# A change to a kernel

A Trainium2 kernel in raw Bass. Each change is traced through the code before it is run; then its result is given, and at the end why.

## The inputs

From the reference program:

~~~python
kernel_name = 'mk_dlrm_tower_d1_rec_r8_547c8e'
~~~

The reference program's inputs, by name, type and shape:

~~~text
r_bottom_output: float32 [512, 128]
ids: int32 [512, 26]
tbl_0: float32 [125000, 128]
tbl_1: float32 [1000, 128]
tbl_2: float32 [1000, 128]
tbl_3: float32 [12500, 128]
tbl_4: float32 [1000, 128]
tbl_5: float32 [12500, 128]
tbl_6: float32 [12500, 128]
tbl_7: float32 [12500, 128]
tbl_8: float32 [1250, 128]
tbl_9: float32 [12500, 128]
tbl_10: float32 [12500, 128]
tbl_11: float32 [12500, 128]
tbl_12: float32 [1250, 128]
tbl_13: float32 [1250, 128]
tbl_14: float32 [12500, 128]
tbl_15: float32 [1250, 128]
tbl_16: float32 [1000, 128]
tbl_17: float32 [1000, 128]
tbl_18: float32 [1000, 128]
tbl_19: float32 [1250, 128]
tbl_20: float32 [1000, 128]
tbl_21: float32 [1000, 128]
tbl_22: float32 [1250, 128]
tbl_23: float32 [1250, 128]
tbl_24: float32 [1000, 128]
tbl_25: float32 [1000, 128]
W_top1: float32 [479, 512]
b_top1: float32 [512]
W_top2: float32 [512, 256]
b_top2: float32 [256]
W_top3: float32 [256, 1]
~~~

## The kernel

This version passes the check below.

~~~python
from contextlib import ExitStack
import concourse.bass as bass
from concourse import mybir
F32 = mybir.dt.float32
F32R = mybir.dt.float32r
I32 = mybir.dt.int32
ALU = mybir.AluOpType
ACT = mybir.ActivationFunctionType
B = 512
D = 128
TABLES = 26
NF = TABLES + 1
LANES = 128
TILES = B // LANES
Q = 4
QP = 32
U = LANES // Q
LOOKED_UP = [1, 2, 4, 16, 17, 18, 20, 21, 24, 25]
NL = len(LOOKED_UP)
GATHERED = [i for i in range(TABLES) if i not in LOOKED_UP]
NG = len(GATHERED)
SLOTS = [0] + [i + 1 for i in GATHERED + LOOKED_UP]
GROUP = 4
GROUPS = [range(a, min(a + GROUP, NG + 1)) for a in range(1, NG + 1, GROUP)]
TURNS = len(GROUPS)
ROWS = 1000
KP = 125
KC = ROWS // KP
HALF = KC // 2
SPREAD = 112
DELTAS = NF // 2
ZG = 9
ZC = NF // ZG
ZK = ZG * DELTAS
H1, H2 = 512, 256
M1, M2 = H1 // 128, H2 // 128
UNIT = 16
UNITS = U // UNIT
BANKS = 4
WARM_UP = 14
OH_RING = 3
HL_RING = 2
RAW_RING = 3
ID_RING = 4
def slot_of(j):
    return 1 + NG + j
def work_order():
    order = []
    behind = {1: (0, 0), 2: (0, 1), 3: (0, 2), 4: (0, 3), 6: (1, 0), 7: (1, 1), 8: (1, 2)}
    for j in range(NL):
        order += [("compare", j, 0), ("look", j, 0)]
        if j in behind:
            order.append(("turn", *behind[j]))
    order += [("gram", 0, 0), ("turn", 1, 3), ("gram", 0, 1), ("gram", 1, 0), ("turn", 2, 0), ("pairs", 0, 0),
              ("gram", 1, 1), ("l1", 0, 0), ("l1", 0, 1), ("turn", 2, 1), ("turn", 2, 2), ("l2", 0, 0), ("l2", 0, 1),
              ("pairs", 1, 0), ("turn", 2, 3), ("l3", 0, 0), ("gram", 2, 0), ("turn", 3, 0), ("gram", 2, 1),
              ("l1", 1, 0), ("l1", 1, 1), ("turn", 3, 1), ("pairs", 2, 0), ("l2", 1, 0), ("l2", 1, 1),
              ("turn", 3, 2), ("l3", 1, 0), ("turn", 3, 3), ("gram", 3, 0), ("gram", 3, 1),
              ("l1", 2, 0), ("l1", 2, 1), ("pairs", 3, 0), ("l2", 2, 0), ("l2", 2, 1), ("l1", 3, 0), ("l1", 3, 1),
              ("l3", 2, 0), ("l2", 3, 0), ("l2", 3, 1), ("l3", 3, 0)]
    return order
ORDER = work_order()
USES = [use for use in ORDER if use[0] not in ("compare", "gram")]
def bank(step, i, part=0):
    return USES.index((step, i, part)) % BANKS
def turn_count(t, g):
    return TURNS * t + g + 1
def tower(nc, bottom, ids, ids_t, tables, w1, b1, w2, b2, w3, out):
    ctx = ExitStack()
    with ctx:
        def sb(name, shape, dt=F32):
            return ctx.enter_context(nc.sbuf_tensor(name, shape, dt))
        def sem(name):
            return ctx.enter_context(nc.semaphore(name))
        ids_sb = sb("ids_sb", [128, TILES * TABLES], I32)
        bot = sb("bot", [128, B])
        rows = sb("rows", [128, TILES, NG, D])
        emb = sb("emb", [128, TILES, LANES, QP])
        gram = sb("gram", [128, 2, NF, U])
        pairs = sb("pairs", [128, NF - 1 + DELTAS, QP])
        z = sb("z", [128, NF * DELTAS])
        zt = sb("zt", [ZK, 2, ZC, LANES])
        h1 = sb("h1", [128, 2, M1, LANES])
        h2 = sb("h2", [128, 2, M2, LANES])
        y = sb("y", [1, B])
        raw = sb("raw", [KP, RAW_RING, KC * D])
        hi = sb("hi", [KP, HL_RING, KC * D], F32R)
        lo = sb("lo", [KP, HL_RING, KC * D], F32R)
        ids_b = sb("ids_b", [128, ID_RING, B], I32)
        onehot = sb("onehot", [KP, OH_RING, HALF, B], F32R)
        row_i = sb("row_i", [KP, KC], I32)
        row_f = sb("row_f", [KP, KC])
        ident = sb("ident", [128, 128])
        w1z = sb("w1z", [ZK, ZC, H1])
        w1b = sb("w1b", [128, H1])
        w2_sb = sb("w2_sb", [128, M1, H2])
        w3_sb = sb("w3_sb", [128, M2])
        b1_sb = sb("b1_sb", [128, M1])
        b2_sb = sb("b2_sb", [128, M2])
        ring = ctx.enter_context(nc.psum_tensor("ring", [128, BANKS, 512], F32))
        gps = ctx.enter_context(nc.psum_tensor("gps", [128, 2 * UNITS, 512], F32))
        ids_in = sem("ids_in")
        bot_in = sem("bot_in")
        w_in = sem("w_in")
        first_raw_in = sem("first_raw_in")
        raw_in = [sem(f"raw_in{k}") for k in range(RAW_RING)]
        idb_in = [sem(f"idb_in{k}") for k in range(ID_RING)]
        rows_in = [[sem(f"rows_in{t}_{g}") for g in range(TURNS)] for t in range(TILES)]
        out_done = sem("out_done")
        ident_set = sem("ident_set")
        ones_set = sem("ones_set")
        pad_set = sem("pad_set")
        row_set = sem("row_set")
        row_ready = sem("row_ready")
        hi_ready = sem("hi_ready")
        lo_ready = sem("lo_ready")
        oh_ready = sem("oh_ready")
        oh_used = sem("oh_used")
        turned = sem("turned")
        emb_look = sem("emb_look")
        emb_bot = sem("emb_bot")
        emb_turned = sem("emb_turned")
        gram_done = sem("gram_done")
        cut_act = sem("cut_act")
        cut_dve = sem("cut_dve")
        pairs_ready = sem("pairs_ready")
        z_ready = sem("z_ready")
        pairs_done = sem("pairs_done")
        zt_ready = sem("zt_ready")
        l1_done = sem("l1_done")
        h1_act = sem("h1_act")
        h1_dve = sem("h1_dve")
        l2_done = sem("l2_done")
        h2_act = sem("h2_act")
        h2_dve = sem("h2_dve")
        l3_done = sem("l3_done")
        y_ready = sem("y_ready")
        block = ctx.enter_context(nc.Block())
        @block.sync
        def _(sp):
            def load_ids(j):
                if j >= ID_RING:
                    sp.wait_ge(oh_ready, 2 * (j - ID_RING + 1))
                sp.dma_start(ids_b[:, j % ID_RING, :],
                             ids_t[j:j + 1, :].broadcast_to([128, B])).then_inc(idb_in[j % ID_RING], 16)
            def load_rows(j, c0, c1, landed):
                table = tables[LOOKED_UP[j]].rearrange("(p k) d -> p (k d)", k=KC)
                for p0, p1 in ((0, SPREAD), (SPREAD, KP)):
                    sp.dma_start(raw[p0:p1, j % RAW_RING, c0 * D:c1 * D],
                                 table[p0:p1, c0 * D:c1 * D]).then_inc(landed, 16)
            load_ids(0)
            load_rows(0, 0, HALF, first_raw_in)
            load_rows(0, HALF, KC, raw_in[0])
            for j in range(1, NL):
                load_ids(j)
                if j >= RAW_RING:
                    sp.wait_ge(lo_ready, 2 * (j - RAW_RING + 1))
                load_rows(j, 0, KC, raw_in[j % RAW_RING])
                if j == NL // 2:
                    sp.dma_start(bot[:], bottom).then_inc(bot_in, 16)
            sp.dma_start(w1z[:], w1[0:ZC * ZK, :].rearrange("(c k) n -> k c n", c=ZC)).then_inc(w_in, 16)
            sp.dma_start(w1b[:], w1[ZC * ZK:, :]).then_inc(w_in, 16)
            sp.dma_start(w2_sb[:], w2.rearrange("(c k) n -> k c n", c=M1)).then_inc(w_in, 16)
            sp.dma_start(w3_sb[:], w3).then_inc(w_in, 16)
            sp.dma_start(b1_sb[:], b1).then_inc(w_in, 16)
            sp.dma_start(b2_sb[:], b2).then_inc(w_in, 16)
            for t in range(TILES):
                sp.wait_ge(y_ready, t + 1)
                sp.dma_start(out[t * LANES:(t + 1) * LANES, :].rearrange("b o -> o b"),
                             y[:, t * LANES:(t + 1) * LANES]).then_inc(out_done, 16)
            sp.wait_ge(out_done, 16 * TILES)
        @block.gpsimd
        def _(pool):
            nc.gpsimd.iota(row_i[:], pattern=[[1, KC]], base=0, channel_multiplier=KC).then_inc(row_set, 1)
            pool.wait_ge(ones_set, 1)
            nc.gpsimd.affine_select(out=ident[:], in_=ident[:], compare_op=ALU.is_equal, fill=0.0, base=0,
                                    pattern=[[-1, 128]], channel_multiplier=1).then_inc(ident_set, 1)
            pool.wait_ge(ids_in, 16)
            for t in range(TILES):
                for g, slots in enumerate(GROUPS):
                    for slot in slots:
                        table = GATHERED[slot - 1]
                        col = t * TABLES + table
                        nc.gpsimd.indirect_dma_start(
                            out=rows[:, t, slot - 1, :], out_offset=None, in_=tables[table],
                            in_offset=bass.IndirectOffsetOnAxis(ap=ids_sb[:, col:col + 1], axis=0),
                        ).then_inc(rows_in[t][g], 16)
        @block.scalar
        def _(act):
            def split(j):
                if j >= HL_RING:
                    act.wait_ge(oh_used, 2 * (j - HL_RING + 1))
                if j == 0:
                    act.wait_ge(first_raw_in, 32)
                    nc.scalar.copy(hi[:, 0, 0:HALF * D], raw[:, 0, 0:HALF * D]).then_inc(hi_ready, 1)
                    act.wait_ge(raw_in[0], 32)
                    nc.scalar.copy(hi[:, 0, HALF * D:], raw[:, 0, HALF * D:]).then_inc(hi_ready, 1)
                    return
                act.wait_ge(raw_in[j % RAW_RING], 32 * (j // RAW_RING + 1))
                nc.scalar.copy(hi[:, j % HL_RING, :], raw[:, j % RAW_RING, :]).then_inc(hi_ready, 2)
            act.dma_start(ids_sb[:], ids).then_inc(ids_in, 16)
            for step, t, part in ORDER:
                if step == "compare":
                    if t == 0:
                        for j in range(HL_RING):
                            split(j)
                elif step == "look":
                    if t + HL_RING < NL:
                        split(t + HL_RING)
                    act.wait_ge(oh_used, 2 * (t + 1))
                    nc.scalar.copy(emb[:, :, :, slot_of(t)],
                                   ring[:, bank(step, t), :].rearrange("d (t p) -> d t p", t=TILES)
                                   ).then_inc(emb_look, 1)
                    if t == NL - 2:
                        act.wait_ge(bot_in, 16)
                        nc.scalar.copy(emb[:, :, :, 0].rearrange("d t (u q) -> d t q u", q=Q),
                                       bot[:].rearrange("d (t q u) -> d t q u", t=TILES, q=Q)).then_inc(emb_bot, 1)
                elif step == "turn":
                    act.wait_ge(turned, turn_count(t, part))
                    b = bank(step, t, part)
                    slots = GROUPS[part]
                    n = len(slots)
                    nc.scalar.copy(emb[:, t, :, slots[0]:slots[0] + n].rearrange("d p f -> d f p"),
                                   ring[:, b, 0:n * LANES].rearrange("d (f p) -> d f p", f=n)
                                   ).then_inc(emb_turned, 1)
                elif step == "gram":
                    if part == 1:
                        continue
                    if t >= 2:
                        act.wait_ge(pairs_ready, 2 * (t - 1))
                    act.wait_ge(gram_done, t * UNITS + 1)
                    nc.scalar.copy(gram[:, t % 2, :, 0:UNIT].rearrange("p g u -> p u g"),
                                   gps[:, t % 2 * UNITS, 0:UNIT * NF].rearrange("p (u g) -> p u g", g=NF)
                                   ).then_inc(cut_act, 1)
                elif step == "pairs":
                    if t >= 2:
                        act.wait_ge(l1_done, 2 * (t - 1))
                    act.wait_ge(pairs_done, t + 1)
                    b = bank(step, t)
                    nc.scalar.copy(zt[:, t % 2, :, :], ring[0:ZK, b, 0:ZC * LANES].rearrange("k (c p) -> k c p", c=ZC)
                                   ).then_inc(zt_ready, 1)
                elif step == "l1":
                    if t == 0:
                        act.wait_ge(w_in, 16 * 6)
                    if t >= 2:
                        act.wait_ge(l2_done, M2 * (t - 1))
                    if part == 0:
                        continue
                    b = bank(step, t, 1)
                    act.wait_ge(l1_done, 2 * t + 2)
                    for n in range(M1 // 2):
                        m = M1 // 2 + n
                        nc.scalar.activation(h1[:, t % 2, m, :], ring[:, b, n * LANES:(n + 1) * LANES], ACT.Relu,
                                             bias=b1_sb[:, m:m + 1]).then_inc(h1_act, 1)
                elif step == "l2":
                    if t >= 2:
                        act.wait_ge(l3_done, t - 1)
                    if part == 1:
                        continue
                    b = bank(step, t, 0)
                    act.wait_ge(l2_done, M2 * t + 1)
                    nc.scalar.activation(h2[:, t % 2, 0, :], ring[:, b, 0:LANES], ACT.Relu,
                                         bias=b2_sb[:, 0:1]).then_inc(h2_act, 1)
                elif step == "l3":
                    b = bank(step, t)
                    act.wait_ge(l3_done, t + 1)
                    nc.scalar.copy(y[0:1, t * LANES:(t + 1) * LANES], ring[0:1, b, 0:LANES]).then_inc(y_ready, 1)
        @block.vector
        def _(dve):
            nc.vector.memset(ident[:], 1.0).then_inc(ones_set, 1)
            dve.wait_ge(row_set, 1)
            nc.vector.tensor_copy(row_f[:], row_i[:]).then_inc(row_ready, 1)
            nc.vector.memset(emb[:, :, :, NF:QP], 0.0).then_inc(pad_set, 1)
            dve.wait_ge(row_ready, 1)
            for step, t, part in ORDER:
                if step == "compare":
                    dve.wait_ge(idb_in[t % ID_RING], 16 * (t // ID_RING + 1))
                    for half in range(2):
                        n = 2 * t + half
                        if n >= OH_RING:
                            dve.wait_ge(oh_used, n - OH_RING + 1)
                        for k in range(HALF):
                            c = half * HALF + k
                            ins = nc.vector.tensor_scalar(onehot[:, n % OH_RING, k, :], ids_b[0:KP, t % ID_RING, :],
                                                          row_f[:, c:c + 1], None, ALU.is_equal)
                        ins.then_inc(oh_ready, 1)
                        if half == 0 or t == 0:
                            start, end = (half * HALF * D, (half + 1) * HALF * D) if t == 0 else (0, KC * D)
                            dve.wait_ge(hi_ready, 2 * t + (half + 1 if t == 0 else 2))
                            if t >= HL_RING:
                                dve.wait_ge(oh_used, 2 * (t - HL_RING + 1))
                            nc.vector.tensor_tensor(lo[:, t % HL_RING, start:end], raw[:, t % RAW_RING, start:end],
                                                    hi[:, t % HL_RING, start:end].bitcast(F32),
                                                    ALU.subtract).then_inc(lo_ready, 1 if t == 0 else 2)
                elif step == "gram":
                    if t >= 2:
                        dve.wait_ge(pairs_ready, 2 * (t - 1))
                    if part == 0:
                        continue
                    dve.wait_ge(gram_done, t * UNITS + 2)
                    nc.vector.tensor_copy(gram[:, t % 2, :, UNIT:2 * UNIT].rearrange("p g u -> p u g"),
                                          gps[:, t % 2 * UNITS + 1, 0:UNIT * NF].rearrange("p (u g) -> p u g", g=NF)
                                          ).then_inc(cut_dve, 1)
                    dve.wait_ge(cut_dve, t + 1)
                    dve.wait_ge(cut_act, t + 1)
                    if t:
                        dve.wait_ge(z_ready, t)
                    nc.vector.transpose(pairs[:, 0:NF - 1, :], gram[:, t % 2, 1:NF, :]).then_inc(pairs_ready, 1)
                    nc.vector.transpose(pairs[:, NF - 1:, :], gram[:, t % 2, 0:DELTAS, :]).then_inc(pairs_ready, 1)
                    dve.wait_ge(pairs_ready, 2 * (t + 1))
                    if t:
                        dve.wait_ge(pairs_done, t)
                    start = pairs[:, 0, 0:1]
                    picked = bass.AP(start.tensor, start.offset, [list(start.ap[0]), [QP + 1, NF], [QP, DELTAS]])
                    nc.vector.tensor_copy(z[:].rearrange("p (g e) -> p g e", g=NF), picked).then_inc(z_ready, 1)
                elif step == "l1":
                    if t == 0:
                        dve.wait_ge(w_in, 16 * 6)
                    if t >= 2:
                        dve.wait_ge(l2_done, M2 * (t - 1))
                    if part == 1:
                        continue
                    b = bank(step, t, 0)
                    dve.wait_ge(l1_done, 2 * t + 1)
                    for m in range(M1 // 2):
                        nc.vector.tensor_scalar(h1[:, t % 2, m, :], ring[:, b, m * LANES:(m + 1) * LANES],
                                                b1_sb[:, m:m + 1], 0.0, ALU.add, ALU.max).then_inc(h1_dve, 1)
                elif step == "l2":
                    if t >= 2:
                        dve.wait_ge(l3_done, t - 1)
                    if part == 0:
                        continue
                    b = bank(step, t, 1)
                    dve.wait_ge(l2_done, M2 * t + 2)
                    nc.vector.tensor_scalar(h2[:, t % 2, 1, :], ring[:, b, 0:LANES],
                                            b2_sb[:, 1:2], 0.0, ALU.add, ALU.max).then_inc(h2_dve, 1)
        @block.tensor
        def _(pe):
            def wait_emptied(step, t, part=0):
                n = USES.index((step, t, part))
                if n < BANKS:
                    return
                was, i, g = USES[n - BANKS]
                if was == "look":
                    pe.wait_ge(emb_look, i + 1)
                elif was == "turn":
                    pe.wait_ge(emb_turned, turn_count(i, g))
                elif was == "pairs":
                    pe.wait_ge(zt_ready, i + 1)
                elif was == "l1":
                    pe.wait_ge(h1_act if g else h1_dve, M1 // 2 * (i + 1))
                elif was == "l2":
                    pe.wait_ge(h2_dve if g else h2_act, i + 1)
                elif was == "l3":
                    pe.wait_ge(y_ready, i + 1)
            pe.wait_ge(ident_set, 1)
            for n in range(WARM_UP):
                nc.tensor.matmul(gps[:, 0, 0:LANES], ident[:], ident[:], start=True, stop=True)
            for step, t, part in ORDER:
                b = bank(step, t, part) if step not in ("gram", "compare") else None
                if step == "look":
                    wait_emptied(step, t)
                    for half in range(2):
                        n = 2 * t + half
                        pe.wait_ge(oh_ready, n + 1)
                        pe.wait_ge(hi_ready, n + 1)
                        for part_of in (hi, lo):
                            if part_of is lo:
                                pe.wait_ge(lo_ready, n + 1)
                            for k in range(HALF):
                                c = HALF * half + k
                                mm = nc.tensor.matmul(ring[:, b, :], part_of[:, t % HL_RING, c * D:(c + 1) * D],
                                                      onehot[:, n % OH_RING, k, :],
                                                      start=(c == 0 and part_of is hi),
                                                      stop=(c == KC - 1 and part_of is lo))
                        mm.then_inc(oh_used, 1)
                elif step == "turn":
                    wait_emptied(step, t, part)
                    slots = GROUPS[part]
                    pe.wait_ge(rows_in[t][part], 16 * len(slots))
                    for n, slot in enumerate(slots):
                        mm = nc.tensor.transpose(ring[:, b, n * LANES:(n + 1) * LANES], rows[:, t, slot - 1, :],
                                                 ident[:])
                    mm.then_inc(turned, 1)
                elif step == "gram":
                    if t == 0:
                        pe.wait_ge(emb_bot, 1)
                        pe.wait_ge(emb_look, NL)
                        pe.wait_ge(pad_set, 1)
                    pe.wait_ge(emb_turned, turn_count(t, TURNS - 1))
                    if t >= 2:
                        pe.wait_ge(cut_dve if part else cut_act, t - 1)
                    for k in range(UNIT):
                        for q in range(Q):
                            one = emb[:, t, Q * (UNIT * part + k) + q, :]
                            mm = nc.tensor.matmul(gps[QP * q:QP * q + QP, t % 2 * UNITS + part, k * NF:(k + 1) * NF],
                                                  one, one[:, 0:NF], start=True, stop=True)
                    mm.then_inc(gram_done, 1)
                elif step == "pairs":
                    wait_emptied(step, t)
                    pe.wait_ge(z_ready, t + 1)
                    for c in range(ZC):
                        mm = nc.tensor.transpose(ring[0:ZK, b, c * LANES:(c + 1) * LANES],
                                                 z[:, c * ZK:(c + 1) * ZK], ident[:])
                    mm.then_inc(pairs_done, 1)
                elif step == "l1":
                    if t == 0:
                        pe.wait_ge(w_in, 16 * 6)
                    wait_emptied(step, t, part)
                    for n in range(M1 // 2):
                        m = part * M1 // 2 + n
                        o = ring[:, b, n * LANES:(n + 1) * LANES]
                        nc.tensor.matmul(o, w1b[:, m * 128:(m + 1) * 128], bot[:, t * LANES:(t + 1) * LANES],
                                         start=True, stop=False)
                        if n == 0:
                            pe.wait_ge(zt_ready, t + 1)
                        for c in range(ZC):
                            mm = nc.tensor.matmul(o, w1z[:, c, m * 128:(m + 1) * 128], zt[:, t % 2, c, :],
                                                  start=False, stop=(c == ZC - 1))
                    mm.then_inc(l1_done, 1)
                elif step == "l2":
                    wait_emptied(step, t, part)
                    for k in range(M1):
                        half, n = divmod(k, M1 // 2)
                        if part == 0:
                            pe.wait_ge(h1_act if half else h1_dve, M1 // 2 * t + n + 1)
                        mm = nc.tensor.matmul(ring[:, b, 0:LANES], w2_sb[:, k, part * 128:(part + 1) * 128],
                                              h1[:, t % 2, k, :], start=(k == 0), stop=(k == M1 - 1))
                    mm.then_inc(l2_done, 1)
                elif step == "l3":
                    wait_emptied(step, t)
                    for k in range(M2):
                        pe.wait_ge(h2_dve if k % 2 else h2_act, t + 1)
                        mm = nc.tensor.matmul(ring[0:1, b, 0:LANES], w3_sb[:, k:k + 1], h2[:, t % 2, k, :],
                                              start=(k == 0), stop=(k == M2 - 1))
                    mm.then_inc(l3_done, 1)
def pair_rows():
    rows = []
    for g in range(NF):
        for delta in range(1, DELTAS + 1):
            i, j = sorted((SLOTS[g], SLOTS[(g + delta) % NF]))
            rows.append(i * (2 * NF - i - 1) // 2 + j - i - 1)
    return rows
def kernel(**inputs):
    import numpy as np
    import concourse.bacc as bacc
    from concourse.bass_utils import run_bass_kernel_spmd
    nc = bacc.Bacc("TRN2", target_bir_lowering=False, num_devices=1)
    arrays = {}
    def given(name, array):
        array = np.ascontiguousarray(array)
        arrays[name] = array
        return nc.dram_tensor(name, array.shape, mybir.dt.from_np(array.dtype), kind="ExternalInput").ap()
    w1 = np.asarray(inputs["W_top1"])
    order = pair_rows() + list(range(NF * DELTAS, w1.shape[0]))
    ids = np.asarray(inputs["ids"]).reshape(TILES, Q, U, TABLES).transpose(0, 2, 1, 3).reshape(TILES, LANES, TABLES)
    bottom_d = given("bottom_t", np.asarray(inputs["r_bottom_output"]).T)
    ids_d = given("ids", ids.transpose(1, 0, 2).reshape(LANES, TILES * TABLES))
    ids_t_d = given("ids_t", ids.reshape(B, TABLES).T[LOOKED_UP])
    tables_d = [given(f"tbl_{i}", inputs[f"tbl_{i}"]) for i in range(TABLES)]
    w1_d = given("w1", w1[order])
    b1_d = given("b1", np.asarray(inputs["b_top1"]).reshape(M1, 128).T)
    w2_d = given("w2", inputs["W_top2"])
    b2_d = given("b2", np.asarray(inputs["b_top2"]).reshape(M2, 128).T)
    w3_d = given("w3", np.asarray(inputs["W_top3"]).reshape(M2, 128).T)
    out_d = nc.dram_tensor("out", (B, 1), F32, kind="ExternalOutput").ap()
    tower(nc, bottom_d, ids_d, ids_t_d, tables_d, w1_d, b1_d, w2_d, b2_d, w3_d, out_d)
    return run_bass_kernel_spmd(nc, [arrays], core_ids=[0]).results[0]["out"]
~~~

## The check

Each version is built for the chip and then run in the instruction-level simulator with its race detector on. The run must end, and the outputs must be finite and agree with the reference within bounds. A version can fail by a data race, a semaphore race, a deadlock, NaN or inf, wrong values, a read of memory that it has not written, or a refusal by the build. The simulator fills memory that was never written with NaN and refuses most reads of bytes that still belong to an earlier tile. The race detector takes semaphore waits and drains, with what follows from them, as order. Queue order serves between TensorE's matmuls and transposes, except in the row-tile case below; on another engine it does not order a compute instruction's write after an earlier compute instruction's read, whatever the distance. It also counts as data races, when nothing orders them, two engines on one PSUM bank and 32-partition quadrant, reads included; two matmuls from different row tiles of one tiling mode into one bank and quadrant; and two Pool instructions in which different Q7 cores both read or both write the same 16 partitions, the cores being counted from each operand's start partition. A wait on an engine's compute instruction covers its earlier compute instructions. Most reads of SBUF or PSUM bytes last written under another tensor's name are refused, padding included.

## Change 1, to the kernel above

~~~diff
--- before.py
+++ after.py
@@ -38,26 +38,30 @@
 UNITS = U // UNIT
 BANKS = 4
 WARM_UP = 14
-OH_RING = 3
+OH_RING = 4
 HL_RING = 2
 RAW_RING = 3
-ID_RING = 4
+ROW_RING = 3
+BY_DVE = HALF - 1
 def slot_of(j):
     return 1 + NG + j
 def work_order():
     order = []
-    behind = {1: (0, 0), 2: (0, 1), 3: (0, 2), 4: (0, 3), 6: (1, 0), 7: (1, 1), 8: (1, 2)}
+    behind = {1: (0, 0), 2: (0, 1), 3: (0, 2), 4: (0, 3), 5: (1, 0), 6: (1, 1), 7: (1, 2), 8: (1, 3), 9: (2, 0)}
+    order += [("compare", 0, 0)]
     for j in range(NL):
-        order += [("compare", j, 0), ("look", j, 0)]
+        if j + 1 < NL:
+            order.append(("compare", j + 1, 0))
+        order.append(("look", j, 0))
         if j in behind:
             order.append(("turn", *behind[j]))
-    order += [("gram", 0, 0), ("turn", 1, 3), ("gram", 0, 1), ("gram", 1, 0), ("turn", 2, 0), ("pairs", 0, 0),
-              ("gram", 1, 1), ("l1", 0, 0), ("l1", 0, 1), ("turn", 2, 1), ("turn", 2, 2), ("l2", 0, 0), ("l2", 0, 1),
-              ("pairs", 1, 0), ("turn", 2, 3), ("l3", 0, 0), ("gram", 2, 0), ("turn", 3, 0), ("gram", 2, 1),
-              ("l1", 1, 0), ("l1", 1, 1), ("turn", 3, 1), ("pairs", 2, 0), ("l2", 1, 0), ("l2", 1, 1),
-              ("turn", 3, 2), ("l3", 1, 0), ("turn", 3, 3), ("gram", 3, 0), ("gram", 3, 1),
-              ("l1", 2, 0), ("l1", 2, 1), ("pairs", 3, 0), ("l2", 2, 0), ("l2", 2, 1), ("l1", 3, 0), ("l1", 3, 1),
-              ("l3", 2, 0), ("l2", 3, 0), ("l2", 3, 1), ("l3", 3, 0)]
+    order += [("gram", 0, 0), ("gram", 0, 1), ("turn", 2, 1), ("gram", 1, 0), ("pairs", 0, 0),
+              ("gram", 1, 1), ("l1", 0, 0), ("l1", 0, 1), ("turn", 2, 2), ("l2", 0, 0), ("l2", 0, 1),
+              ("pairs", 1, 0), ("turn", 2, 3), ("l3", 0, 0), ("l1", 1, 0), ("gram", 2, 0), ("gram", 2, 1),
+              ("l1", 1, 1), ("turn", 3, 0), ("pairs", 2, 0), ("l2", 1, 0), ("l2", 1, 1), ("turn", 3, 1),
+              ("l1", 2, 0), ("l1", 2, 1), ("l3", 1, 0), ("turn", 3, 2), ("l2", 2, 0), ("l2", 2, 1),
+              ("turn", 3, 3), ("gram", 3, 0), ("gram", 3, 1), ("l3", 2, 0), ("pairs", 3, 0),
+              ("l1", 3, 0), ("l1", 3, 1), ("l2", 3, 0), ("l2", 3, 1), ("l3", 3, 0)]
     return order
 ORDER = work_order()
 USES = [use for use in ORDER if use[0] not in ("compare", "gram")]
@@ -74,7 +78,7 @@
             return ctx.enter_context(nc.semaphore(name))
         ids_sb = sb("ids_sb", [128, TILES * TABLES], I32)
         bot = sb("bot", [128, B])
-        rows = sb("rows", [128, TILES, NG, D])
+        rows = sb("rows", [128, ROW_RING, NG, D])
         emb = sb("emb", [128, TILES, LANES, QP])
         gram = sb("gram", [128, 2, NF, U])
         pairs = sb("pairs", [128, NF - 1 + DELTAS, QP])
@@ -86,10 +90,14 @@
         raw = sb("raw", [KP, RAW_RING, KC * D])
         hi = sb("hi", [KP, HL_RING, KC * D], F32R)
         lo = sb("lo", [KP, HL_RING, KC * D], F32R)
-        ids_b = sb("ids_b", [128, ID_RING, B], I32)
+        idt_i = sb("idt_i", [NL, B], I32)
+        idt = sb("idt", [NL, B], F32R)
+        pick_row = sb("pick_row", [NL, NL, 128], F32R)
+        far = sb("far", [KP, 2, B])
         onehot = sb("onehot", [KP, OH_RING, HALF, B], F32R)
         row_i = sb("row_i", [KP, KC], I32)
         row_f = sb("row_f", [KP, KC])
+        neg_row = sb("neg_row", [KP, KC])
         ident = sb("ident", [128, 128])
         w1z = sb("w1z", [ZK, ZC, H1])
         w1b = sb("w1b", [128, H1])
@@ -104,7 +112,7 @@
         w_in = sem("w_in")
         first_raw_in = sem("first_raw_in")
         raw_in = [sem(f"raw_in{k}") for k in range(RAW_RING)]
-        idb_in = [sem(f"idb_in{k}") for k in range(ID_RING)]
+        idt_in = sem("idt_in")
         rows_in = [[sem(f"rows_in{t}_{g}") for g in range(TURNS)] for t in range(TILES)]
         out_done = sem("out_done")
         ident_set = sem("ident_set")
@@ -114,7 +122,12 @@
         row_ready = sem("row_ready")
         hi_ready = sem("hi_ready")
         lo_ready = sem("lo_ready")
-        oh_ready = sem("oh_ready")
+        idt_ready = sem("idt_ready")
+        pick_ready = sem("pick_ready")
+        ids_spread = sem("ids_spread")
+        far_ready = sem("far_ready")
+        oh_dve = sem("oh_dve")
+        oh_act = sem("oh_act")
         oh_used = sem("oh_used")
         turned = sem("turned")
         emb_look = sem("emb_look")
@@ -138,21 +151,15 @@
         block = ctx.enter_context(nc.Block())
         @block.sync
         def _(sp):
-            def load_ids(j):
-                if j >= ID_RING:
-                    sp.wait_ge(oh_ready, 2 * (j - ID_RING + 1))
-                sp.dma_start(ids_b[:, j % ID_RING, :],
-                             ids_t[j:j + 1, :].broadcast_to([128, B])).then_inc(idb_in[j % ID_RING], 16)
             def load_rows(j, c0, c1, landed):
                 table = tables[LOOKED_UP[j]].rearrange("(p k) d -> p (k d)", k=KC)
                 for p0, p1 in ((0, SPREAD), (SPREAD, KP)):
                     sp.dma_start(raw[p0:p1, j % RAW_RING, c0 * D:c1 * D],
                                  table[p0:p1, c0 * D:c1 * D]).then_inc(landed, 16)
-            load_ids(0)
+            sp.dma_start(idt_i[:], ids_t).then_inc(idt_in, 16)
             load_rows(0, 0, HALF, first_raw_in)
             load_rows(0, HALF, KC, raw_in[0])
             for j in range(1, NL):
-                load_ids(j)
                 if j >= RAW_RING:
                     sp.wait_ge(lo_ready, 2 * (j - RAW_RING + 1))
                 load_rows(j, 0, KC, raw_in[j % RAW_RING])
@@ -178,11 +185,13 @@
             pool.wait_ge(ids_in, 16)
             for t in range(TILES):
                 for g, slots in enumerate(GROUPS):
+                    if t >= ROW_RING:
+                        pool.wait_ge(turned, turn_count(t - ROW_RING, g))
                     for slot in slots:
                         table = GATHERED[slot - 1]
                         col = t * TABLES + table
                         nc.gpsimd.indirect_dma_start(
-                            out=rows[:, t, slot - 1, :], out_offset=None, in_=tables[table],
+                            out=rows[:, t % ROW_RING, slot - 1, :], out_offset=None, in_=tables[table],
                             in_offset=bass.IndirectOffsetOnAxis(ap=ids_sb[:, col:col + 1], axis=0),
                         ).then_inc(rows_in[t][g], 16)
         @block.scalar
@@ -201,16 +210,31 @@
             act.dma_start(ids_sb[:], ids).then_inc(ids_in, 16)
             for step, t, part in ORDER:
                 if step == "compare":
+                    act.wait_ge(ids_spread, 2 * t + 2)
                     if t == 0:
-                        for j in range(HL_RING):
-                            split(j)
+                        act.wait_ge(row_ready, 2)
+                    for half in range(2):
+                        c = half * HALF + BY_DVE
+                        if t:
+                            act.wait_ge(oh_act, 2 * (t - 1) + half + 1)
+                        nc.scalar.activation(far[:, half, :], gps[0:KP, 2 + t % 2, :], ACT.Abs,
+                                             bias=neg_row[:, c:c + 1]).then_inc(far_ready, 1)
+                    for half in range(2):
+                        n = 2 * t + half
+                        act.wait_ge(far_ready, n + 1)
+                        if n >= OH_RING:
+                            act.wait_ge(oh_used, n - OH_RING + 1)
+                        nc.scalar.activation(onehot[:, n % OH_RING, BY_DVE, :], far[:, half, :], ACT.Relu,
+                                             bias=1.0, scale=-1.0).then_inc(oh_act, 1)
+                    if t < HL_RING:
+                        split(t)
                 elif step == "look":
-                    if t + HL_RING < NL:
-                        split(t + HL_RING)
                     act.wait_ge(oh_used, 2 * (t + 1))
                     nc.scalar.copy(emb[:, :, :, slot_of(t)],
                                    ring[:, bank(step, t), :].rearrange("d (t p) -> d t p", t=TILES)
                                    ).then_inc(emb_look, 1)
+                    if t + HL_RING < NL:
+                        split(t + HL_RING)
                     if t == NL - 2:
                         act.wait_ge(bot_in, 16)
                         nc.scalar.copy(emb[:, :, :, 0].rearrange("d t (u q) -> d t q u", q=Q),
@@ -270,20 +294,26 @@
             nc.vector.memset(ident[:], 1.0).then_inc(ones_set, 1)
             dve.wait_ge(row_set, 1)
             nc.vector.tensor_copy(row_f[:], row_i[:]).then_inc(row_ready, 1)
+            nc.vector.tensor_scalar(neg_row[:], row_i[:], -1.0, None, ALU.mult).then_inc(row_ready, 1)
+            dve.wait_ge(ident_set, 1)
+            nc.vector.tensor_copy(pick_row[:], ident[0:NL, 0:NL].unsqueeze(2).broadcast_to([NL, NL, 128])
+                                  ).then_inc(pick_ready, 1)
             nc.vector.memset(emb[:, :, :, NF:QP], 0.0).then_inc(pad_set, 1)
-            dve.wait_ge(row_ready, 1)
+            dve.wait_ge(idt_in, 16)
+            nc.vector.tensor_copy(idt[:], idt_i[:]).then_inc(idt_ready, 1)
+            dve.wait_ge(row_ready, 2)
             for step, t, part in ORDER:
                 if step == "compare":
-                    dve.wait_ge(idb_in[t % ID_RING], 16 * (t // ID_RING + 1))
+                    dve.wait_ge(ids_spread, 2 * t + 1)
                     for half in range(2):
                         n = 2 * t + half
                         if n >= OH_RING:
                             dve.wait_ge(oh_used, n - OH_RING + 1)
-                        for k in range(HALF):
+                        for k in range(BY_DVE):
                             c = half * HALF + k
-                            ins = nc.vector.tensor_scalar(onehot[:, n % OH_RING, k, :], ids_b[0:KP, t % ID_RING, :],
+                            ins = nc.vector.tensor_scalar(onehot[:, n % OH_RING, k, :], gps[0:KP, t % 2, :],
                                                           row_f[:, c:c + 1], None, ALU.is_equal)
-                        ins.then_inc(oh_ready, 1)
+                        ins.then_inc(oh_dve, 1)
                         if half == 0 or t == 0:
                             start, end = (half * HALF * D, (half + 1) * HALF * D) if t == 0 else (0, KC * D)
                             dve.wait_ge(hi_ready, 2 * t + (half + 1 if t == 0 else 2))
@@ -358,17 +388,29 @@
                 nc.tensor.matmul(gps[:, 0, 0:LANES], ident[:], ident[:], start=True, stop=True)
             for step, t, part in ORDER:
                 b = bank(step, t, part) if step not in ("gram", "compare") else None
-                if step == "look":
+                if step == "compare":
+                    if t == 0:
+                        pe.wait_ge(pick_ready, 1)
+                        pe.wait_ge(idt_ready, 1)
+                    if t >= 2:
+                        pe.wait_ge(oh_dve, 2 * (t - 1))
+                        pe.wait_ge(far_ready, 2 * (t - 1))
+                    for bank_of in (0, 2):
+                        nc.tensor.matmul(gps[:, bank_of + t % 2, :], pick_row[:, t, :], idt[:], start=True, stop=True
+                                         ).then_inc(ids_spread, 1)
+                elif step == "look":
                     wait_emptied(step, t)
                     for half in range(2):
                         n = 2 * t + half
-                        pe.wait_ge(oh_ready, n + 1)
+                        pe.wait_ge(oh_dve, n + 1)
                         pe.wait_ge(hi_ready, n + 1)
                         for part_of in (hi, lo):
                             if part_of is lo:
                                 pe.wait_ge(lo_ready, n + 1)
                             for k in range(HALF):
                                 c = HALF * half + k
+                                if part_of is hi and k == BY_DVE:
+                                    pe.wait_ge(oh_act, n + 1)
                                 mm = nc.tensor.matmul(ring[:, b, :], part_of[:, t % HL_RING, c * D:(c + 1) * D],
                                                       onehot[:, n % OH_RING, k, :],
                                                       start=(c == 0 and part_of is hi),
@@ -379,7 +421,7 @@
                     slots = GROUPS[part]
                     pe.wait_ge(rows_in[t][part], 16 * len(slots))
                     for n, slot in enumerate(slots):
-                        mm = nc.tensor.transpose(ring[:, b, n * LANES:(n + 1) * LANES], rows[:, t, slot - 1, :],
+                        mm = nc.tensor.transpose(ring[:, b, n * LANES:(n + 1) * LANES], rows[:, t % ROW_RING, slot - 1, :],
                                                  ident[:])
                     mm.then_inc(turned, 1)
                 elif step == "gram":
~~~

### Trace

1. Hunks in order.
- Constants: `OH_RING` 3 to 4, `ID_RING` gone, `ROW_RING = 3`, `BY_DVE = HALF - 1 = 3`.
- `work_order`: each compare is issued one look ahead; turns and tail are reordered.
- Buffers: `rows` has 3 slots; `ids_b` is replaced by `idt_i`, `idt`, `pick_row`, `far`; `neg_row` is new.
- Semaphores: `idt_in`, `idt_ready`, `pick_ready`, `ids_spread`, `far_ready`, `oh_dve`, `oh_act` replace `idb_in` and `oh_ready`.
- sync: one id load, and the per-table id loads and their waits are gone.
- gpsimd: waits on `turned` before row set 3.
- scalar: Abs and Relu make chunk 3 of each half; the splits move.
- vector: makes `neg_row`, `pick_row`, `idt`, and compares from `gps`.
- tensor: broadcasts ids into `gps` banks `t % 2` and `2 + t % 2`; look waits on two onehot semaphores.

2. Space in SBUF bytes per partition: ids_sb 416, bot 2048, rows 24576, emb 65536, gram 6912, pairs 4992, z 1404, zt 3072, h1 4096, h2 2048, y 2048, raw 12288, hi and lo 16384, idt_i and idt 4096, pick_row 5120, far 4096, onehot 32768, three row arrays 96, ident 512, w1z 6144, w1b 2048, w2 4096, small 32. The sum is 204828. The Trainium skill's SBUF page gives about 208 KiB usable, so about 8,000 remain. PSUM stays at 4 + 4 banks.

3. Are the new operands right? `pick_row[k, j, :]` is `ident[k, j]`, made after `ident_set`. The matmul with `pick_row[:, t, :]` as [10, 128] and `idt` as [10, 512] gives `idt[t, n]` on all 128 partitions, 512 fp32, one bank. Both operands are written as F32R by `tensor_copy`. Ids are at most 999, ten bits, times one, with zero for the rest. That should be exact, although the Trainium skill does not state the F32R width. The K=10 matmul sits at row tile 0, as does everything else in these banks, so no second row tile of one mode appears.

4. Does the scalar arithmetic give a onehot? `far = |id + neg_row|`, then Relu of `1 - far`: 1 at distance 0, and 0 at distance 1 or more. For half 1, `c = 4 + 3 = 7`, matching look's `c = HALF*half + k` at k=3. DVE fills k = 0..2, so all four chunks are written. The ScalarE page says scale and bias may be immediates or pointers and that abs and relu are in every set. `bias=1.0` is a float constant, whose lowering is not printed.

5. First reads. `idt_i` is read after `idt_in` 16, `idt` after `idt_ready`, `pick_row` after `pick_ready`. Both `row_f` and `neg_row` are covered by `row_ready` 2 on DVE and on ACT. `gps` bank 0 at t=0 is overwritten by PE after the warm-up on the same queue, and DVE waits `ids_spread` 1, ACT 2. The startup chain memset, affine_select, `pick_row` has no loop, since Pool needs only `ones_set`.

6. Can the id banks be overwritten while being read? PE compare t waits `oh_dve` and `far_ready` at 2(t-1). At t=2 that is 2: both halves of t=0 on DVE, and both Abs reads. At t=9 it is 16, which closes t=7, the last user of banks 1 and 3. DVE reads banks 0/1 and ACT banks 2/3, so the readers never share a bank; PE is then writing the other parity.

7. Gram reuses `gps`. Gram (0,0) writes bank 0, last read by DVE compare 8; look 8 waited for `oh_dve` 18. Gram (0,1) in bank 1 follows look 9's wait for 20. Banks 2 and 3 were read by Abs; look 9 waited for `oh_act` 20, and that wait covers the earlier ACT instructions. Gram (2,0) waits `cut_act` 1, (2,1) `cut_dve` 1, and the t=3 pair waits for 2.

8. Onehot slots: n=4 waits `oh_used` 1 on both writers, which is look 0 half 0 in slot 0; n=19 waits for 16, freeing n=15. Look needs `oh_dve` n+1 before k=0, and `oh_act` n+1 before k=3 of the hi pass; the lo pass comes later. `far[:, half]` is rewritten after `oh_act` 2(t-1)+half+1, exactly its reader, and Relu waits `far_ready` n+1. No same-engine hazard on `onehot` or `far` is left to queue order.

9. Could the lookahead lock up? First trips: PE issues compares 0 and 1 without waiting on data from each other. ACT makes far and onehot 0 and 1, `split(0)`, then compare 1 and `split(1)`. DVE compare 1 needs `hi_ready` 4, which that split gives. Look 0 then needs `oh_dve` 2, `oh_act` 2, `lo_ready` 2: met. ACT look 0 waits `oh_used` 2, copies and runs `split(2)`, giving the 6 that DVE compare 2 needs. PE compare 2 needs counts of 2, already there.
   Middle, t=5: compare 6 waits for 10, the requirement of look 4. ACT n=12 and 13 wait `oh_used` 9 and 10, look 4. `split(6)` ran at ACT look 4 and needs 10; its raw load needs `lo_ready` 8, from lo 3. Last: compare 9 precedes look 8, with `split(9)` at look 7. No wait points forward.

10. Row ring: Pool before set 3 group g waits `turned` at g+1. PE issues turns in ascending (t, g), so this names turn (0, g), reader of exactly the same slots of ring slot 0. Turns 0 need only set 0, so Pool is never waited on circularly. `rows_in[t][g]` remains one semaphore per group, waited at 64.

11. Raw, hi and lo: the raw load j waits `lo_ready` 2(j-2); lo waited for hi, so both readers of the slot are done. `split(j)` waits `oh_used` 2(j-1), and look j-2 had waited on its lo. The removed id waits guarded only `ids_b`, which is gone.

12. Tail order against each wait. DVE gram (1,1) needs `pairs_done` 1; pairs 0 stands before it. Gram (2,1) needs 2 and pairs 1 is before; gram (3,1) needs 3 and pairs 2 is before. Pairs 2 needs `z_ready` 3 from gram (2,1), before it. ACT pairs 3 needs `l1_done` 4, met by l1 (1,1). Gram (2,0) needs `emb_turned` 12, after turn (2,3); gram (3,0) needs 16, after turn (3,3).

13. h1 at t=2 needs `l2_done` 2, at t=3 needs 4; l2 (0,1) and l2 (1,1) stand earlier. h2 at t=2 needs `l3_done` 1, at t=3 needs 2; l3 0 and l3 1 are earlier. Each family keeps ascending t and part, so counts name what is meant. The ring use indices give l1 (1,0) as use 29, waiting use 25, l2 (0,1), through `h2_dve` 1; l1 (2,0) is 36, waiting 32, pairs 2, through `zt_ready` 3. Both are earlier, and `wait_emptied` recomputes from `USES`.

14. Weighing: no race, cycle or unwritten read was found. The riskiest new access is PE's overwriting of the `gps` id banks under two readers, closed by `pe.wait_ge(oh_dve, 2 * (t - 1))` and `pe.wait_ge(far_ready, 2 * (t - 1))`. Remaining doubt lies in builder acceptance of `bias=1.0` and `unsqueeze`, and in F32R exactness. The forecast is a pass.

Verdict before the run: it passes the check (chance of passing: 88 in 100).

### Result

The version passed the check. It also gave the right result on a Trainium2 chip.

## Why change 1 passed

A near version failed with a data race:

~~~text
PsumBankConflict: PSUM bank conflict (core 0): Activation READ(gps) and the earlier DVE READ(gps) both use PSUM bank 4, partitions 0-31, and nothing orders them: the earlier instruction is DVE instruction #9 and engine Activation is only synchronized with DVE instructions through #6.
[cut]
~~~

From that version to this one:

~~~diff
--- before.py
+++ after.py
@@ -211,5 +211,5 @@
             for step, t, part in ORDER:
                 if step == "compare":
-                    act.wait_ge(ids_spread, t + 1)
+                    act.wait_ge(ids_spread, 2 * t + 2)
                     if t == 0:
                         act.wait_ge(row_ready, 2)
@@ -218,5 +218,5 @@
                         if t:
                             act.wait_ge(oh_act, 2 * (t - 1) + half + 1)
-                        nc.scalar.activation(far[:, half, :], gps[0:KP, t % 2, :], ACT.Abs,
+                        nc.scalar.activation(far[:, half, :], gps[0:KP, 2 + t % 2, :], ACT.Abs,
                                              bias=neg_row[:, c:c + 1]).then_inc(far_ready, 1)
                     for half in range(2):
@@ -305,5 +305,5 @@
             for step, t, part in ORDER:
                 if step == "compare":
-                    dve.wait_ge(ids_spread, t + 1)
+                    dve.wait_ge(ids_spread, 2 * t + 1)
                     for half in range(2):
                         n = 2 * t + half
@@ -396,6 +396,7 @@
                         pe.wait_ge(oh_dve, 2 * (t - 1))
                         pe.wait_ge(far_ready, 2 * (t - 1))
-                    nc.tensor.matmul(gps[:, t % 2, :], pick_row[:, t, :], idt[:], start=True, stop=True
-                                     ).then_inc(ids_spread, 1)
+                    for bank_of in (0, 2):
+                        nc.tensor.matmul(gps[:, bank_of + t % 2, :], pick_row[:, t, :], idt[:], start=True, stop=True
+                                         ).then_inc(ids_spread, 1)
                 elif step == "look":
                     wait_emptied(step, t)
~~~

The easiest place to break is the pair of readers of the spread ids. DVE compares straight from PSUM while ACT takes its `ACT.Abs` from PSUM in the same compare step, and nothing orders one after the other. The rule, from the check and the PSUM page: two engines on one bank and quadrant conflict, reads included.

This version gives each reader its own copy. `for bank_of in (0, 2)` writes the ids twice; DVE reads `gps[0:KP, t % 2, :]` and ACT reads `gps[0:KP, 2 + t % 2, :]`. The waits follow the two increments per table: `2 * t + 1` for DVE's copy, `2 * t + 2` for ACT's.

The near version had one matmul and both engines on `gps[..., t % 2, :]`. Its message names an Activation READ and a DVE READ of `gps` in bank 4, likely `gps` bank 0 behind the four banks of `ring`, so likely table 0. ACT was synchronized with DVE only through #6, while the read was #9.

Reuse is closed too: PE's compare t waits for `oh_dve` and `far_ready` at `2 * (t - 1)`, and the looks' waits on `oh_dve` and `oh_act` cover the grams that take the banks over.

The trace in hindsight. Step 6 decided it: it put DVE on banks 0/1 and ACT on banks 2/3 and said that the readers never share a bank, which is what the near version lacked. Step 14 then ranked PE's overwriting as the riskiest access, although the near failure was between the two readers. The byte total 204828, the waits of 10 at table 6, and ring uses 29 and 36 all recount.

The pass settles the doubts of steps 4 and 14: the build takes `bias=1.0` and `unsqueeze`, and F32R carried these ids well enough for the check and for the chip's result.

To carry over. When a change lets a second engine read a PSUM result beside the first, check that the two reads use different banks or quadrants or are ordered by a wait. If the result is duplicated, recount the semaphore values for each copy and the waits before each bank is overwritten.
